# Layer norm, cross-attention with rotary keys, and a routed mixture of experts

A Trainium2 kernel in raw Bass, and a series of changes to it. Each change is traced through the code, then its result is given.

The kernel normalises 1024 tokens in eight tiles of 128, attends each to 64 rotary context keys over 16 heads, and then adds a shared expert and eight of 64 routed experts per token. The tensor engine runs folded projections, scores, transposes and expert products through eight PSUM banks; the scalar engine does exponentials, SiLU and copies, and the vector engine does softmax, routing and gating. GPSIMD scatters each normalised row with its weights into `xe_table` at a computed slot, and later scatter-adds expert outputs into four DRAM tables that are added to `x`. The sync queue loads weights and the gathered rows. Ordering beyond an engine's own program order is by explicit semaphores: counts of completed instructions, and 16 per DMA.

## The inputs

The reference program's inputs, by name, type and shape:

~~~text
x: float32 [4, 256, 256]
ctx_512: float32 [4, 64, 64]
L0_xattn_Wq: float32 [2048, 256]
L0_xattn_w_kc_q: float32 [16, 128, 192]
L0_xattn_w_kc_kv: float32 [16, 128, 64]
L0_xattn_W_qr: float32 [16, 192, 64]
L0_xattn_W_kr: float32 [16, 64, 64]
L0_xattn_Wo: float32 [256, 2048]
L0_ffn_router_weight: float32 [64, 256]
L0_ffn_e_bias: float32 [64]
L0_ffn_w_gate: float32 [64, 256, 88]
L0_ffn_w_up: float32 [64, 256, 88]
L0_ffn_w_down: float32 [64, 88, 256]
L0_ffn_sh_gate: float32 [256, 88]
L0_ffn_sh_up: float32 [256, 88]
L0_ffn_sh_down: float32 [88, 256]
~~~

## The kernel

This version passes the check below. Parts that the changes do not touch are left out, as marked.

~~~python
import concourse.bass as bass
from concourse import mybir
from contextlib import ExitStack
P = 128
BATCH, SEQ, DIM = 4, 256, 256
TOK = BATCH * SEQ
TILES = TOK // P
TPB = SEQ // P
KEYS, DC = 64, 64
HEADS, HK, DQ, RK = 16, 128, 192, 64
PAIRS = HEADS // 2
QC = 2
QP = DQ // QC
CH = DIM // P
EXP, GRP, EPG = 64, 8, 8
TOPG, TOPK, FF = 4, 8, 88
CAP = 128
SCALE = 2.5
EPS = 1e-5
OUTS = 4
WARM = 3
NSUM = 4
TABLE = [m % 4 if m < 48 else m % 3 if m < 60 else m % 2 for m in range(EXP)]
CLOSING = (3, 2, 0, 1)
BIG = 3.0e38
PICKED = 2048.0
FAR = CAP - PICKED
NOROW = 2.0 * EXP * CAP
ROW = DIM + EXP + 4
C_NUM = DIM + EXP
C_IDENT = 0
C_KEY = C_IDENT + P
C_TOK = C_KEY + EXP
C_COS = C_TOK + TILES
C_SIN = C_COS + DC
C_TRI = C_SIN + DC
C_ALL = C_TRI + P
def program(nc, a, out, dbg):
    f32, f16, u32 = mybir.dt.float32, mybir.dt.float16, mybir.dt.uint32
    ALU, ACT, AX = mybir.AluOpType, mybir.ActivationFunctionType, mybir.AxisListType
    ctx = ExitStack()
    with ctx:
        def sb(name, shape, dt=f32):
            return ctx.enter_context(nc.sbuf_tensor(name, shape, dt))
        def sem(name):
            return ctx.enter_context(nc.semaphore(name))
        xe_table = nc.dram_tensor("xe_table", (EXP * CAP, ROW), f32, kind="Internal").ap()
        sums = [nc.dram_tensor(f"sums{s}", (TOK + CAP, DIM), f32, kind="Internal").ap() for s in range(NSUM)]
# ... lines 49 to 51 left out
        hnT = sb("hnT", [P, CH, TOK])
        bd = sb("bd", [P, BATCH, 2, KEYS])
        g_sb = sb("g_sb", [P, CH, BATCH, PAIRS, P])
        v_sb = sb("v_sb", [P, BATCH, PAIRS, DIM])
# ... lines 56 to 59 left out
        def view(base, off, *dims):
            n = 1
            for d in dims:
                n *= d
            ap = base[:, off:off + n]
            if len(dims) == 2:
                ap = ap.rearrange("p (a b) -> p a b", b=dims[1])
            if len(dims) == 3:
                ap = ap.rearrange("p (a b c) -> p a b c", b=dims[1], c=dims[2])
            if len(dims) == 4:
                ap = ap.rearrange("p (a b c d) -> p a b c d", b=dims[1], c=dims[2], d=dims[3])
            return ap
# ... lines 72 to 86 left out
        WG = EPG * CH * 2 * FF
        WD = EPG * DIM
        WSLOTS = 4
# ... lines 90 to 97 left out
        XS = 3
# ... lines 99 to 103 left out
        YS = 4
        ysb = [view(v_flat, 2560 + s * 512, 2, DIM) for s in range(YS)]
        sg_sh = view(v_flat, 4608, 512)
        SLOT = GRP * ROW
        acc = [view(g_flat, 2 * SLOT, TILES, DIM), view(g_flat, SLOT, TILES, DIM), view(g_flat, 0, TILES, DIM),
               view(v_flat, 5120, TILES, DIM)]
        at = [0]
        def take(*dims):
            n = 1
            for d in dims:
                n *= d
            v = view(small, at[0], *dims)
            at[0] += n
            return v
        rmax, rsum = take(2, HEADS), take(2, HEADS)
        stats, mv = take(TILES, 6), take(TILES, 2)
        veps, lnv, rs0, rs1, rstd = take(TILES), take(TILES), take(TILES), take(TILES), take(TILES)
        ebias = take(EXP)
        el, sc = take(EXP), take(EXP)
        s0 = take(EXP + 1)
        pair = take(GRP, EPG * (EPG - 1) // 2)
        gsum = take(2 * GRP)
        top4 = take(2 * 8)
        msk = take(EXP)
        rep = take(EXP + 1)
        top8, key8 = take(8), take(TOPK)
        wsum = take(TILES)
        key, keys = take(EXP), take(EXP)
        shw = view(region, 25536, 2 * CH, FF)
        shd = view(region, 24064, DIM)
        rw = view(region, 25216, CH, EXP)
        pick16 = region[:, 24320:24576].bitcast(f16).rearrange("p (t e) -> p t e", e=EXP)
        assert at[0] <= 2048
        rows8 = sb("rows8", [P, TILES * TOPK], u32)
        ident = const[:, C_IDENT:C_IDENT + P]
        bank = [ctx.enter_context(nc.psum_tensor(f"bank{i}", [P, 512], f32)) for i in range(8)]
        names = ("ld_const ld_x ld_ctx ld_wqr0 ld_wqr1 ld_wkr ld_wkcq0 ld_wkcq1 ld_wq0 ld_wq1 ld_wkv ld_wo ld_router ld_sh ld_empty "
                 "wkr_zero filled zeroed ctx_roped bd_zero zero_ok num_ok prep_mm prep_act prep_dve stats1 rstd1 hn1 "
                 "scores nmax expd probs pt pt_sb attn x_ok stats2 rstd2 hn2 "
                 "hn2T hn2T_sb logits elog pick slot_read rows weights spread "
                 "sh_gu sh_act sh_h sh_dn sh_added "
                 "tx xt_ok gu silu h th ht_ok dn y_ok "
                 "added outd d_chain a_chain small_ok").split()
        S = {n: sem(n) for n in names}
        s_w = [sem(f"ld_expert{s}") for s in range(WSLOTS)]
        s_xe = [[sem(f"ld_rows{s}_{pr}") for pr in range(4)] for s in range(XS)]
        s_sum = [sem(f"summed{s}") for s in range(NSUM)]
        s_acc = [[sem(f"ld_sums{s}_{q}") for q in range(OUTS)] for s in range(NSUM)]
        def sums_after(m, s):
            return 16 * TABLE[:max(m, 0)].count(s)
        block = ctx.enter_context(nc.Block())
        TPV = 2 * PAIRS
        items = ([("A", n) for n in range(2)] + [("K", 0)] + [("E", n) for n in range(2)]
# ... lines 157 to 159 left out
        NI = len(items)
        NV = NI - 4 - TPV
        bank_of = [n % 8 if n < NV else 4 + (n - NV) % 4 for n in range(NI)]
        by_act = [n < 13 or n % 2 == 0 for n, it in enumerate(items[:NV])]
        by_act += [j % 3 == 0 for j in range(4 + TPV)]
        def out_by(n):
            a = sum(by_act[:n + 1])
            return a, n + 1 - a
        def move_out(eng, kind, j, n, copy, done):
            b = bank[bank_of[n]]
            if kind == "K":
                eng.wait_ge(S["bd_zero"], 1)
                src = b[:, 0:256].rearrange("p (b k) -> p b k", b=BATCH)
                copy(bd[0:DC, :, 0, :], src[0:DC])
                copy(bd[DC:P, :, 1, :], src[DC:P]).then_inc(done, 1)
            if kind == "A":
                copy(a_sb[:, 4 * j:4 * j + 4, :], b[:, :].rearrange("p (a k) -> p a k", a=4)).then_inc(done, 1)
# ... lines 177 to 191 left out
        def _(sp):
            for j in range(2):
# ... lines 194 to 196 left out
                if j == 0:
                    sp.dma_start(ctx_sb[:, :, :], a["ctx"]).then_inc(S["ld_ctx"], 16)
                    sp.dma_start(const[:, :], a["const"]).then_inc(S["ld_const"], 16)
            sp.wait_ge(S["wkr_zero"], 1)
            for h2 in range(2):
                hs = slice(h2 * RK, (h2 + 1) * RK)
                sp.dma_start(wkr[hs, :, h2, :], a["wkr"][hs]).then_inc(S["ld_wkr"], 16)
            for j in range(2):
                hs = slice(8 * j, 8 * j + 8)
# ... lines 206 to 214 left out
            for i in range(EPG):
                sp.dma_start(xe_table[i * GRP * CAP:(i + 1) * GRP * CAP, :].rearrange("(s g) m -> s g m", g=GRP),
                             empty.unsqueeze(1).to_broadcast([P, GRP, ROW])).then_inc(S["filled"], 16)
            sp.wait_ge(S["zero_ok"], 1)
            for s in range(NSUM):
                sp.dma_start(sums[s].rearrange("(t p) m -> p t m", p=P),
                             zeros.unsqueeze(1).to_broadcast([P, TILES + 1, DIM])).then_inc(S["zeroed"], 16)
            def load_weights(n):
                i, pr = n // 4, n % 4
                s, gs = i % WSLOTS, slice(2 * pr, 2 * pr + 2)
                sp.dma_start(wgu_sb[s][:, gs], a["wgu"][i, :, gs]).then_inc(s_w[s], 16)
                sp.dma_start(wdn_sb[s][0:FF, gs], a["wdn"][i, :, gs]).then_inc(s_w[s], 16)
            def load_rows(n):
                i, pr = n // 4, n % 4
                gs = slice(2 * pr, 2 * pr + 2)
                src = xe_table[i * GRP * CAP:(i + 1) * GRP * CAP, :].rearrange("(s g) m -> s g m", g=GRP)
                sp.dma_start(xe[i % XS][:, gs, :], src[:, gs, :]).then_inc(s_xe[i % XS][pr], 16)
            sp.wait_ge(S["prep_mm"], NI)
            sp.dma_start(shd[0:FF, :], a["shd"]).then_inc(S["ld_sh"], 16)
            for n in range(3 * 4):
                load_weights(n)
            sp.wait_ge(S["attn"], TILES)
            for n in range(3 * 4, 4 * 4):
                load_weights(n)
            sp.wait_ge(S["spread"], 16 * TILES * TOPK)
            for n in range(4 * XS):
                load_rows(n)
            LAG = 3
# ... lines 243 to 265 left out
        def _(pe):
            mm, tr = nc.tensor.matmul, nc.tensor.transpose
            def settle(n):
                act, dve = out_by(n)
                pe.wait_ge(S["prep_act"], act)
                if dve:
                    pe.wait_ge(S["prep_dve"], dve)
            def scores(t):
                if t >= 2:
                    pe.wait_ge(S["expd"], t - 1)
                for half in range(2):
                    if t == 0:
                        settle(NV - 5 if half == 0 else NV - 1)
                    for c in range(CH):
                        last = mm(bank[2 * (t % 2) + half][:, :], hnT[:, c, t * P:(t + 1) * P],
                                  g_sb[:, c, t // TPB, 4 * half:4 * half + 4, :].rearrange("p a b -> p (a b)"),
                                  start=(c == 0), stop=(c == CH - 1))
                last.then_inc(S["scores"], 1)
            pe.wait_ge(S["bd_zero"], 1)
            for w in range(WARM):
                mm(bank[0][:, :], bd[:, 0].rearrange("p h k -> p (h k)"), bd[:, :, :, :].rearrange("p b h k -> p (b h k)"),
                   start=True, stop=True)
            seen = set()
            for n, (kind, j) in enumerate(items):
                b = bank[bank_of[n]]
                if n == NV:
                    scores(0)
                if n == NV + 8:
                    scores(1)
                if n >= 8:
                    settle(n - 8 if n < NV else max(n - 4, NV - 1))
                first = kind not in seen
                seen.add(kind)
                if kind == "K":
                    pe.wait_ge(S["ctx_roped"], 1)
                    pe.wait_ge(S["ld_const"], 16)
                    for c in range(2):
                        last = tr(b[:, c * P:(c + 1) * P], kvr[:, c, :], ident)
                if kind == "A":
                    pe.wait_ge(S[f"ld_wqr{j}"], 16)
                    pe.wait_ge(S[f"ld_wkcq{j}"], 16)
                    for q in range(4):
                        for c in range(QC):
                            for h2 in range(2):
                                h = 8 * j + 2 * q + h2
                                last = mm(b[h2 * RK:(h2 + 1) * RK, q * HK:(q + 1) * HK], wqr[0:QP, h, c, :],
                                          wkcq[0:QP, h, c, :], start=(c == 0), stop=(c == QC - 1))
                if kind == "E":
# ... lines 314 to 316 left out
                    for q in range(4):
                        p = 4 * j + q
                        last = mm(b[:, q * P:(q + 1) * P], a_sb[:, p, :], wkr[:, p, :, :].rearrange("p a d -> p (a d)"),
                                  start=True, stop=True)
                if kind == "C":
                    settle(items.index(("E", j // 2)))
                    pe.wait_ge(S[f"ld_wq{j // 2}"], 16)
                    for q in range(2):
                        for h2 in range(2):
                            h = 4 * j + 2 * q + h2
                            last = mm(b[h2 * DC:(h2 + 1) * DC, q * DIM:(q + 1) * DIM], e_sb[:, h, :], wq[:, h, :],
                                      start=True, stop=True)
                if kind == "F":
# ... lines 330 to 337 left out
                if kind == "H":
                    pe.wait_ge(S["hn1"], 2 * j + 2)
                    for q in range(2):
                        for c in range(CH):
# ... lines 342 to 348 left out
                if kind == "V":
                    p, bp = j // 2, j % 2
                    for q in range(2):
                        last = mm(b[:, q * DIM:(q + 1) * DIM],
                                  bd[:, 2 * bp + q, :, :].rearrange("p h k -> p (h k)"),
                                  f_sb[:, p, :], start=True, stop=True)
                last.then_inc(S["prep_mm"], 1)
            def turn_probs(t):
                pe.wait_ge(S["probs"], t + 1)
                if t:
                    pe.wait_ge(S["pt_sb"], 2 * t)
                for half in range(2):
                    if t == 0:
                        settle(NI - 4 + half)
                    for q in range(4):
                        p = 4 * half + q
                        last = tr(bank[4 + half][:, q * P:(q + 1) * P], p_sb[:, t % 2, p * P:(p + 1) * P], ident)
                    last.then_inc(S["pt"], 1)
            def attend(t, half):
                if half == 0 and t:
                    pe.wait_ge(S["x_ok"], t)
                if half == 0 and t >= 3:
                    pe.wait_ge(S["slot_read"], t - 2)
                if t == 0:
                    settle(NI - 1)
                pe.wait_ge(S["pt_sb"], 2 * t + 1 + half)
                for p in range(4 * half, 4 * half + 4):
                    last = mm(bank[6][:, 0:DIM], pt_sb[:, t % 2, p, :], v_sb[:, t // TPB, p, :],
                              start=(p == 0), stop=(p == PAIRS - 1))
                return last
            turned, routed = [0], [0]
            def bank7_read():
                if turned[0]:
                    pe.wait_ge(S["hn2T_sb"], turned[0])
                if routed[0]:
                    pe.wait_ge(S["elog"], routed[0])
            def turn_hn2(t):
                pe.wait_ge(S["hn2"], t + 1)
                bank7_read()
                for c in range(CH):
                    last = tr(bank[7][:, c * P:(c + 1) * P], hn[:, t, c * P:(c + 1) * P], ident)
                last.then_inc(S["hn2T"], 1)
                turned[0] = t + 1
            def route_logits(t):
                bank7_read()
                if t == 0:
                    pe.wait_ge(S["ld_router"], 32)
                for c in range(CH):
                    last = mm(bank[7][:, 256:256 + EXP], hnT[:, c, t * P:(t + 1) * P], rw[:, c, :],
                              start=(c == 0), stop=(c == CH - 1))
                last.then_inc(S["logits"], 1)
                routed[0] = t + 1
            def slot_numbers(t):
                pe.wait_ge(S["pick"], t + 1)
                if t >= TILES - 2:
                    pe.wait_ge(S["slot_read"], t)
                    pe.wait_ge(S["x_ok"], TILES)
                o = bank[6][:, 256:256 + EXP]
                last = mm(o, near16[:, :], pick16[:, t, :], start=True, stop=(t == 0))
                for q in range(t):
                    last = mm(o, ones16[:, :], pick16[:, q, :], start=False, stop=(q == t - 1))
                return last
            def shared_gate_up(half):
                if half == 0:
                    pe.wait_ge(S["ld_sh"], 32)
                    pe.wait_ge(S["expd"], TILES)
                pe.wait_ge(S["hn2T_sb"], 4 * half + 4)
                for gu in range(2):
                    for c in range(CH):
                        last = mm(bank[2 * half + gu][0:FF, :], shw[:, gu * CH + c, :],
                                  hnT[:, c, half * 512:(half + 1) * 512], start=(c == 0), stop=(c == CH - 1))
                last.then_inc(S["sh_gu"], 1)
# ... lines 421 to 450 left out
            def turn_rows(n):
                i, pr = n // 4, n % 4
                pe.wait_ge(s_xe[i % XS][pr], 16 * (i // XS + 1))
                if n >= 2:
                    pe.wait_ge(S["xt_ok"], n - 1)
                for q in range(2):
                    for c in range(CH):
                        last = tr(bank[n % 2][:, (q * CH + c) * P:(q * CH + c + 1) * P],
                                  xe[i % XS][:, 2 * pr + q, c * P:(c + 1) * P], ident)
                last.then_inc(S["tx"], 1)
            def gate_up(n):
                i, pr = n // 4, n % 4
                if pr == 0:
                    pe.wait_ge(s_w[i % WSLOTS], 16 * EPG * (i // WSLOTS + 1))
                pe.wait_ge(S["xt_ok"], n + 1)
                if n >= 2:
                    pe.wait_ge(S["h"], n - 1)
                for q in range(2):
                    for c in range(CH):
                        last = mm(bank[2 + n % 2][:, q * 2 * FF:(q + 1) * 2 * FF], xt[n % 2][:, q, c, :],
                                  wgu_sb[i % WSLOTS][:, 2 * pr + q, c, :], start=(c == 0), stop=(c == CH - 1))
                last.then_inc(S["gu"], 1)
            def turn_hidden(n):
                pe.wait_ge(S["h"], n + 1)
                if n >= 2:
                    pe.wait_ge(S["ht_ok"], n - 1)
                for q in range(2):
                    last = tr(bank[4 + n % 2][0:FF, q * CAP:(q + 1) * CAP], hw[n % 2][:, q, :], ident)
                last.then_inc(S["th"], 1)
            def down(n):
                i, pr = n // 4, n % 4
                pe.wait_ge(S["ht_ok"], n + 1)
                if n >= 2:
                    pe.wait_ge(S["y_ok"], n - 1)
                for q in range(2):
                    last = mm(bank[6 + n % 2][:, q * DIM:(q + 1) * DIM], ht[n % 2][0:FF, q, :],
                              wdn_sb[i % WSLOTS][0:FF, 2 * pr + q, :], start=True, stop=True)
                last.then_inc(S["dn"], 1)
            pe.wait_ge(S["sh_added"], TILES // 2)
            pe.wait_ge(S["slot_read"], TILES)
            NP = EXP // 2
            for n in range(NP + 3):
                if n < NP:
                    turn_rows(n)
                if 2 <= n < NP + 2:
                    turn_hidden(n - 2)
                if 1 <= n < NP + 1:
                    gate_up(n - 1)
                if n >= 3:
                    down(n - 3)
        @block.scalar
        def _(act):
            A = nc.scalar.activation
            nc.scalar.preload_act_table_set("natural_log_exp_and_others")
            def copy_out(o, i):
                return A(o, i, ACT.Copy)
            def rsqrt_seed(ts, ready, n, done):
                act.wait_ge(ready, n)
                A(lnv[:, ts], veps[:, ts], ACT.Ln, scale=-2.0).then_inc(S["a_chain"], 1)
                act.wait_ge(S["a_chain"], n)
                A(rs0[:, ts], lnv[:, ts], ACT.Exp, scale=-0.5).then_inc(done, 1)
            def exp_scores(t, h0=0, h1=HEADS):
                if h0 == 0:
                    act.wait_ge(S["nmax"], t + 1)
                    if t >= 2:
                        act.wait_ge(S["pt"], 2 * (t - 1))
                for h in range(h0, h1):
                    last = A(p_sb[:, t % 2, h * KEYS:(h + 1) * KEYS],
                             bank[2 * (t % 2) + h // 8][:, h % 8 * KEYS:(h % 8 + 1) * KEYS], ACT.Exp,
                             bias=rmax[:, t % 2, h:h + 1], accum_out=rsum[:, t % 2, h:h + 1])
                if h1 == HEADS:
                    last.then_inc(S["expd"], 1)
            for n, (kind, j) in enumerate(items):
                if n == 11:
                    rsqrt_seed(slice(0, TILES), S["stats1"], 1, S["rstd1"])
                if by_act[n]:
                    act.wait_ge(S["prep_mm"], n + 1)
                    move_out(act, kind, j, n, copy_out, S["prep_act"])
                if n >= NV and by_act[n]:
                    q = (n - NV) // 3
                    if q < 6:
                        exp_scores(q // 4, 4 * (q % 4), 4 * (q % 4) + 4)
            exp_scores(1, 8)
            for t in range(TILES + 1):
                if t < TILES:
# ... lines 536 to 544 left out
                    act.wait_ge(S["a_chain"], t + 1)
                    A(rs0[:, t - 1:t], lnv[:, t - 1:t], ACT.Exp, scale=-0.5).then_inc(S["rstd2"], 1)
                if t >= 1:
                    act.wait_ge(S["hn2T"], t)
                    act.wait_ge(S["scores"], t)
                    A(hnT[:, :, (t - 1) * P:t * P], bank[7][:, 0:DIM].rearrange("p (c q) -> p c q", c=CH),
                      ACT.Copy).then_inc(S["hn2T_sb"], 1)
                if t + 2 < TILES:
                    exp_scores(t + 2, 0, 8)
                if t >= 1:
                    act.wait_ge(S["logits"], t)
                    if t >= 2:
                        act.wait_ge(S["pick"], t - 1)
                    A(el, bank[7][:, 256:256 + EXP], ACT.Exp, scale=-1.0).then_inc(S["elog"], 1)
                if t + 2 < TILES:
                    exp_scores(t + 2, 8, 16)
            for half in range(2):
                act.wait_ge(S["sh_gu"], half + 1)
                if half:
                    act.wait_ge(S["sh_h"], half)
                A(sg_sh[0:FF, :], bank[2 * half][0:FF, :], ACT.Silu).then_inc(S["sh_act"], 1)
            def rows_out(n):
                act.wait_ge(S["tx"], n + 1)
                if n >= 2:
                    act.wait_ge(S["gu"], n - 1)
                A(xt[n % 2], bank[n % 2][:, :].rearrange("p (q c s) -> p q c s", q=2, c=CH),
                  ACT.Copy).then_inc(S["xt_ok"], 1)
            def hidden_out(n):
                act.wait_ge(S["th"], n + 1)
                if n >= 2:
                    act.wait_ge(S["dn"], n - 1)
                A(ht[n % 2][0:FF], bank[4 + n % 2][0:FF, 0:2 * CAP].rearrange("p (q s) -> p q s", q=2),
                  ACT.Copy).then_inc(S["ht_ok"], 1)
            def silu(n):
                act.wait_ge(S["gu"], n + 1)
                if n >= 2:
                    act.wait_ge(S["h"], n - 1)
                A(sg[n % 2], bank[2 + n % 2][:, 0:4 * FF].rearrange("p (q u f) -> p q u f", q=2, u=2)[:, :, 0, :],
                  ACT.Silu).then_inc(S["silu"], 1)
            NP = EXP // 2
# ... lines 585 to 590 left out
                    silu(n - 1)
        @block.vector
        def _(dve):
            V = nc.vector
            n_chain = [0]
            def then(ins):
                n_chain[0] += 1
                ins.then_inc(S["d_chain"], 1)
                dve.wait_ge(S["d_chain"], n_chain[0])
            def mark(ins):
                n_chain[0] += 1
                ins.then_inc(S["d_chain"], 1)
                return n_chain[0]
            def after(value):
                dve.wait_ge(S["d_chain"], value)
            V.memset(bd[:, :, :, :], 0.0).then_inc(S["bd_zero"], 1)
            V.memset(wkr, 0.0).then_inc(S["wkr_zero"], 1)
            V.memset(zeros, 0.0).then_inc(S["zero_ok"], 1)
            V.memset(ones16[:, :], 1.0)
            V.memset(hn[:, :, C_NUM:ROW], 0.0)
            V.memset(top4, BIG)
            V.memset(s0[:, EXP:EXP + 1], 1e-20)
            V.memset(rep[:, EXP:EXP + 1], -BIG)
            then(V.memset(gsum, BIG))
            dve.wait_ge(S["ld_ctx"], 16)
            dve.wait_ge(S["ld_const"], 16)
            V.tensor_copy(near16[:, :], const[:, C_TRI:C_TRI + P])
            V.tensor_copy(hn[:, :, C_NUM].bitcast(u32), const[:, C_TOK:C_TOK + TILES])
            cosv, sinv = const[:, C_COS:C_COS + DC], const[:, C_SIN:C_SIN + DC]
            hd = DC // 2
            for c in range(2):
                V.tensor_tensor(kvt[:, c, 0:hd], ctx_sb[:, c, hd:DC], sinv[:, 0:hd], ALU.mult)
                V.tensor_tensor(kvt[:, c, hd:DC], ctx_sb[:, c, 0:hd], sinv[:, hd:DC], ALU.mult)
                then(V.tensor_tensor(kvr[:, c, 0:DC], ctx_sb[:, c, :], cosv, ALU.mult))
                then(V.tensor_tensor(kvr[:, c, 0:DC], kvr[:, c, 0:DC], kvt[:, c, :], ALU.add))
                last = V.tensor_copy(kvr[:, c, DC:2 * DC], kvr[:, c, 0:DC])
            last.then_inc(S["ctx_roped"], 1)
            def ln_stats(t):
                then(V.bn_stats(stats[:, t, :], x[:, t, :]))
                return V.bn_aggr(mv[:, t, :], stats[:, t, :])
            def refine(ts):
                then(V.tensor_tensor(rs1[:, ts], rs0[:, ts], veps[:, ts], ALU.mult))
                then(V.tensor_tensor(rs1[:, ts], rs1[:, ts], rs0[:, ts], ALU.mult))
                then(V.scalar_tensor_tensor(rstd[:, ts], rs1[:, ts], 1.5, rs0[:, ts], ALU.add, ALU.mult))
            dve.wait_ge(S["ld_x"], 16)
            for t in range(TILES):
                last = ln_stats(t)
            then(last)
            V.tensor_scalar(veps, mv[:, :, 1], EPS, -0.5, ALU.add, ALU.mult).then_inc(S["stats1"], 1)
            dve.wait_ge(S["rstd1"], 1)
            refine(slice(0, TILES))
            for t in range(TILES):
                V.tensor_scalar(hn[:, t, 0:DIM], x[:, t, :], mv[:, t, 0:1], rstd[:, t:t + 1],
                                ALU.subtract, ALU.mult).then_inc(S["hn1"], 1)
            def softmax_max(t, half):
                if half == 0:
                    dve.wait_ge(S["scores"], t + 1)
                    if t >= 2:
                        dve.wait_ge(S["expd"], t - 1)
                last = V.tensor_reduce(rmax[:, t % 2, 8 * half:8 * half + 8],
                                       bank[2 * (t % 2) + half][:, :].rearrange("p (h k) -> p h k", h=8),
                                       AX.X, ALU.max, negate=True)
                if half == 1:
                    last.then_inc(S["nmax"], 1)
            heads = p_sb.rearrange("p b (h k) -> p b h k", h=HEADS)
            for n, (kind, j) in enumerate(items):
                if not by_act[n]:
                    dve.wait_ge(S["prep_mm"], n + 1)
                    move_out(dve, kind, j, n, V.tensor_copy, S["prep_dve"])
                if n == NV:
                    softmax_max(0, 0)
                    softmax_max(0, 1)
                if n == NV + 13:
                    dve.wait_ge(S["expd"], 1)
                    then(V.reciprocal(rsum[:, 0, :], rsum[:, 0, :]))
                    V.tensor_tensor(heads[:, 0], heads[:, 0],
                                    rsum[:, 0, :].unsqueeze(2).to_broadcast([P, HEADS, KEYS]),
                                    ALU.mult).then_inc(S["probs"], 1)
                if n == NV + 8:
                    softmax_max(1, 0)
                    softmax_max(1, 1)
            for t in range(TILES + 3):
                at1 = t - 1 if 1 <= t <= TILES else None
                pk = t - 2 if 2 <= t < TILES + 2 else None
                pl = t - 3 if t >= 3 else None
                nm = t + 1 if t + 1 < TILES else None
                mx = t + 2 if t + 2 < TILES else None
                if t:
                    dve.wait_ge(S["attn"], t)
                if pl is not None:
                    num = bank[6][:, 256:256 + EXP]
                    q = mark(V.scalar_tensor_tensor(key, num, -float(GRP), const[:, C_KEY:C_KEY + EXP],
                                                    ALU.mult, ALU.add))
                if at1 is not None:
                    V.tensor_tensor(x[:, at1, :], x[:, at1, :], bank[6][:, 0:DIM], ALU.add).then_inc(S["x_ok"], 1)
                if pl is not None:
                    after(q)
                    V.scalar_tensor_tensor(keys, num, FAR, key, ALU.is_lt, ALU.mult).then_inc(S["slot_read"], 1)
                if at1 is not None:
                    dve.wait_ge(S["x_ok"], at1 + 1)
                    a1 = mark(V.bn_stats(stats[:, at1, :], x[:, at1, :]))
                if pl is not None:
                    dve.wait_ge(S["slot_read"], pl + 1)
                    q = mark(V.max(key8, keys))
                if at1 is not None:
                    after(a1)
                    a1 = mark(V.bn_aggr(mv[:, at1, :], stats[:, at1, :]))
                if pl is not None:
                    after(q)
                    V.tensor_scalar(rows8[:, pl * TOPK:(pl + 1) * TOPK], key8, -1.0, NOROW, ALU.mult, ALU.add
                                    ).then_inc(S["rows"], 1)
                if at1 is not None:
                    after(a1)
                    V.tensor_scalar(veps[:, at1:at1 + 1], mv[:, at1, 1:2], EPS, -0.5, ALU.add, ALU.mult
                                    ).then_inc(S["stats2"], 1)
                if pk is not None:
                    dve.wait_ge(S["elog"], pk + 1)
                    p = mark(V.tensor_scalar_add(s0[:, 0:EXP], el, 1.0))
                if pk is not None:
                    after(p)
                    p = mark(V.reciprocal(s0[:, 0:EXP], s0[:, 0:EXP]))
                if pk is not None:
                    after(p)
                    p = mark(V.tensor_tensor(sc, s0[:, 0:EXP], ebias, ALU.add))
                if pk is not None:
                    after(p)
                    g = sc.rearrange("p (g e) -> p g e", g=GRP)
                    o = 0
                    for d in range(1, EPG):
                        last = V.tensor_tensor(pair[:, :, o:o + EPG - d], g[:, :, 0:EPG - d], g[:, :, d:EPG], ALU.add)
                        o += EPG - d
                    p = mark(last)
                if nm is not None:
                    dve.wait_ge(S["expd"], nm + 1)
                    n = mark(V.reciprocal(rsum[:, nm % 2, :], rsum[:, nm % 2, :]))
                if pk is not None:
                    after(p)
                    p = mark(V.tensor_reduce(gsum[:, 0:GRP], pair, AX.X, ALU.max))
                if nm is not None:
                    after(n)
                    V.tensor_tensor(heads[:, nm % 2], heads[:, nm % 2],
                                    rsum[:, nm % 2, :].unsqueeze(2).to_broadcast([P, HEADS, KEYS]),
                                    ALU.mult).then_inc(S["probs"], 1)
                if at1 is not None:
                    dve.wait_ge(S["rstd2"], at1 + 1)
                    ts = slice(at1, at1 + 1)
                    a1 = mark(V.scalar_tensor_tensor(rs1[:, ts], rs0[:, ts], veps[:, ts], rs0[:, ts],
# ... lines 738 to 748 left out
                if at1 is not None:
                    after(a1)
                    V.tensor_scalar(hn[:, at1, 0:DIM], x[:, at1, :], mv[:, at1, 0:1], rstd[:, at1:at1 + 1],
                                    ALU.subtract, ALU.mult).then_inc(S["hn2"], 1)
                if pk is not None:
                    after(p)
# ... lines 755 to 767 left out
                if pk is not None:
                    after(p)
                    V.tensor_single_scalar(pick16[:, pk, :], rep[:, 0:EXP], -BIG, ALU.is_equal).then_inc(S["pick"], 1)
                    then(V.scalar_tensor_tensor(s0, rep, -BIG, s0, ALU.is_equal, ALU.mult,
                                                accum_out=wsum[:, pk:pk + 1]))
                    then(V.reciprocal(wsum[:, pk:pk + 1], wsum[:, pk:pk + 1]))
                    V.tensor_scalar(hn[:, pk, DIM:DIM + EXP], s0[:, 0:EXP], wsum[:, pk:pk + 1], SCALE,
                                    ALU.mult, ALU.mult).then_inc(S["weights"], 1)
            for half in range(2):
                dve.wait_ge(S["sh_act"], half + 1)
                V.tensor_tensor(h_sh[0:FF, half * 512:(half + 1) * 512], sg_sh[0:FF, :], bank[2 * half + 1][0:FF, :],
                                ALU.mult).then_inc(S["sh_h"], 1)
            for j in range(TILES // 2):
                dve.wait_ge(S["sh_dn"], j + 1)
                b = bank[(4, 5, 2, 3)[j]]
                V.tensor_tensor(x[:, 2 * j:2 * j + 2, :], x[:, 2 * j:2 * j + 2, :],
                                b[:, :].rearrange("p (t m) -> p t m", t=2), ALU.add).then_inc(S["sh_added"], 1)
            def hidden(n):
                i, pr = n // 4, n % 4
                dve.wait_ge(S["silu"], n + 1)
                if n >= 2:
                    dve.wait_ge(S["th"], n - 1)
                for q in range(2):
                    g = 2 * pr + q
                    last = V.scalar_tensor_tensor(
                        hw[n % 2][:, q, :], sg[n % 2][:, q, :],
                        xe[i % XS][:, g, DIM + GRP * g + i:DIM + GRP * g + i + 1],
                        bank[2 + n % 2][:, (2 * q + 1) * FF:(2 * q + 2) * FF], ALU.mult, ALU.mult)
                last.then_inc(S["h"], 1)
            def y_out(n):
                dve.wait_ge(S["dn"], n + 1)
                for s in range(NSUM):
                    if sums_after(2 * (n - YS + 1), s) > 0:
                        dve.wait_ge(s_sum[s], sums_after(2 * (n - YS + 1), s))
                V.tensor_copy(ysb[n % YS], bank[6 + n % 2][:, :].rearrange("p (q m) -> p q m", q=2)
                              ).then_inc(S["y_ok"], 1)
            def add_sums(k, q):
                s, ts = CLOSING[k], slice(q * TILES // OUTS, (q + 1) * TILES // OUTS)
                dve.wait_ge(s_acc[s][q], 16)
                if k:
                    dve.wait_ge(S["added"], (k - 1) * OUTS + q + 1)
                V.tensor_tensor(x[:, ts, :], x[:, ts, :], acc[s][:, ts, :], ALU.add).then_inc(S["added"], 1)
            NP = EXP // 2
# ... lines 811 to 814 left out
                    y_out(n - 3)
                q = n - (NP + 3 - OUTS)
                if q >= 0:
                    add_sums(0, q)
            for k in range(1, NSUM):
                for q in range(OUTS):
                    add_sums(k, q)
        @block.gpsimd
        def _(pool):
            G = nc.gpsimd
            pool.wait_ge(S["filled"], 16 * EPG)
            for t in range(TILES):
                pool.wait_ge(S["rows"], t + 1)
                pool.wait_ge(S["weights"], t + 1)
                for m in range(t * TOPK, (t + 1) * TOPK):
                    G.indirect_dma_start(
                        out=xe_table[:, :], out_offset=bass.IndirectOffsetOnAxis(ap=rows8[:, m:m + 1], axis=0),
                        in_=hn[:, t, :], in_offset=None,
                        bounds_check=EXP * CAP - 1, oob_is_err=False).then_inc(S["spread"], 16)
            pool.wait_ge(S["zeroed"], 16 * NSUM)
            for n in range(EXP // 2):
                i, pr = n // 4, n % 4
                pool.wait_ge(S["y_ok"], n + 1)
                for q in range(2):
                    m = 2 * n + q
                    s = TABLE[m]
                    if sums_after(m, s):
                        pool.wait_ge(s_sum[s], sums_after(m, s))
                    G.indirect_dma_start(
                        out=sums[s][:, :],
                        out_offset=bass.IndirectOffsetOnAxis(
                            ap=xe[i % XS][:, 2 * pr + q, C_NUM:C_NUM + 1].bitcast(u32), axis=0),
                        in_=ysb[n % YS][:, q, :], in_offset=None, compute_op=ALU.add).then_inc(s_sum[s], 16)
def constants():
# ... lines 849 to 854 left out
    inv = (1.0 / np.float32(10000.0) ** (np.arange(0, DC, 2, dtype=np.float32) / np.float32(DC))).astype(np.float32)
    fr = np.arange(KEYS, dtype=np.float32)[:, None] * inv[None, :]
    cos, sin = np.repeat(np.cos(fr), 2, -1), np.repeat(np.sin(fr), 2, -1)
    sin[:, :DC // 2] *= -1.0
    c[:, C_COS:C_COS + DC] = np.tile(cos, (P // KEYS, 1))
    c[:, C_SIN:C_SIN + DC] = np.tile(sin, (P // KEYS, 1))
    c[:, C_TRI:C_TRI + P] = np.triu(np.ones((P, P)), 1) - PICKED * np.eye(P)
    return c
def empty_row():
    import numpy as np
    r = np.zeros((P, ROW), np.float32)
    r[:, C_NUM] = (TOK + np.arange(P)).astype(np.uint32).view(np.float32)
    return r
def kernel(**inputs):
# ... lines 869 to 872 left out
    def pack(w):
        e, r, c = w.shape
        return w.reshape(GRP, EPG, r // P, P, c).transpose(1, 3, 0, 2, 4)
    gate, up = pack(v["ffn_w_gate"]), pack(v["ffn_w_up"])
    d = {
# ... lines 878 to 888 left out
        "ebias": np.tile(v["ffn_e_bias"].reshape(1, EXP), (P, 1)),
# ... lines 890 to 896 left out
    for name, arr in d.items():
        arr = np.ascontiguousarray(arr)
        arrays[f"in_{name}"] = arr
        aps[name] = nc.dram_tensor(f"in_{name}", arr.shape, mybir.dt.float32, kind="ExternalInput").ap()
    out = nc.dram_tensor("out", (TOK, DIM), mybir.dt.float32, kind="ExternalOutput").ap()
# ... lines 902 to 905 left out
~~~

## The check

Each version is built for the chip and then run in the instruction-level simulator with its race detector on. The run must end, and the outputs must be finite and agree with the reference within bounds. A version can fail by a data race (a PSUM bank conflict among them), a semaphore race, a deadlock, NaN or inf, wrong values, a read of memory that it has not written, or a refusal by the build. The simulator fills memory that was never written with NaN and refuses most reads of bytes that still belong to an earlier tile.

## Change 1, to the kernel above

~~~diff
--- before.py
+++ after.py
@@ -281,10 +281,12 @@
                                   g_sb[:, c, t // TPB, 4 * half:4 * half + 4, :].rearrange("p a b -> p (a b)"),
                                   start=(c == 0), stop=(c == CH - 1))
                 last.then_inc(S["scores"], 1)
+            def warm(count):
+                for w in range(count):
+                    mm(bank[0][:, :], bd[:, 0].rearrange("p h k -> p (h k)"),
+                       bd[:, :, :, :].rearrange("p b h k -> p (b h k)"), start=True, stop=True)
             pe.wait_ge(S["bd_zero"], 1)
-            for w in range(WARM):
-                mm(bank[0][:, :], bd[:, 0].rearrange("p h k -> p (h k)"), bd[:, :, :, :].rearrange("p b h k -> p (b h k)"),
-                   start=True, stop=True)
+            warm(WARM)
             seen = set()
             for n, (kind, j) in enumerate(items):
                 b = bank[bank_of[n]]
@@ -488,6 +490,8 @@
                 last.then_inc(S["dn"], 1)
             pe.wait_ge(S["sh_added"], TILES // 2)
             pe.wait_ge(S["slot_read"], TILES)
+            pe.wait_ge(S["spread"], 16 * (TILES * TOPK - 8))
+            warm(9)
             NP = EXP // 2
             for n in range(NP + 3):
                 if n < NP:
~~~

The change moves the opening matmuls into a helper, `warm`, and calls it again before the expert loop, with nine matmuls into `bank[0]` after a wait for `spread` to reach `16 * (TILES * TOPK - 8)`. Two things are to be checked: whether every earlier reader of `bank[0]` has finished when `warm(9)` writes it, and whether that value of `spread` is well defined with several scatters in flight.

`shared_gate_up(0)` writes `bank[0]`, and the scalar engine reads it with `A(sg_sh[0:FF, :], bank[2 * half][0:FF, :], ACT.Silu)`. The vector engine passes `dve.wait_ge(S["sh_act"], half + 1)` for both halves before its four `sh_added` additions, and `pe.wait_ge(S["sh_added"], TILES // 2)` asks for all four. Score readers lie behind the older `pe.wait_ge(S["expd"], TILES)`. `turn_rows(0)` follows on the same engine, whose matmuls complete in program order. The bank is free.

The GPSIMD loop issues 64 scatters, each with `.then_inc(S["spread"], 16)`. GPSIMD waits on `filled` before the loop and on `rows` and `weights` in it, never on `spread`, so the scatters can be in flight together. The new wait asks for 16 * 56 = 896 out of 1024.

The Trainium skill, "DMA: Bandwidth & Descriptors", states that a DMA's engines post their increments independently, so a later DMA's early ones can fill the count. Thus 896 may be any 56 scatters or parts of all 64. On a chip nothing is harmed, since `warm(9)` touches only `bd` and `bank[0]`, but the detector refuses a wait whose value names no definite set.

Verdict: it fails with a semaphore race.

Result: the version failed with a semaphore race.

~~~text
SemaphoreRace: PE (I-938) waits for semaphore $147 spread >= 896, which can be met by Pool (I-3177) (incremented it to 16), Pool (I-3180) (incremented it to 32), Pool (I-3183) (incremented it to 48), Pool (I-3186) (incremented it to 64), Pool (I-3189) (incremented it to 80), Pool (I-3192) (incremented it to 96), Pool (I-3195) (incremented it to 112), Pool (I-3198) (incremented it to 128), Pool (I-3203) (incremented it to 144), Pool (I-3206) (incremented it to 160), Pool (I-3209) (incremented it to 176), Pool (I-3212) (incremented it to 192), Pool (I-3215) (incremented it to 208), Pool (I-3218) (incremented it to 224), Pool (I-3221) (incremented it to 240), Pool (I-3224) (incremented it to 256), Pool (I-3229) (incremented it to 272), Pool (I-3232) (incremented it to 288), Pool (I-3235) (incremented it to 304), Pool (I-3238) (incremented it to 320), Pool (I-3241) (incremented it to 336), Pool (I-3244) (incremented it to 352), Pool (I-3247) (incremented it to 368), Pool (I-3250) (incremented it to 384), Pool (I-3255) (incremented it to 400), Pool (I-3258) (incremented it to 416), Pool (I-3261) (incremented it to 432), Pool (I-3264) (incremented it to 448), Pool (I-3267) (incremented it to 464), Pool (I-3270) (incremented it to 480), Pool (I-3273) (incremented it to 496), Pool (I-327 [cut]
~~~

## Change 2, to the kernel above

~~~diff
--- before.py
+++ after.py
@@ -128,6 +128,7 @@
         rep = take(EXP + 1)
         top8, key8 = take(8), take(TOPK)
         wsum = take(TILES)
+        mark_sb = take(1)
         key, keys = take(EXP), take(EXP)
         shw = view(region, 25536, 2 * CH, FF)
         shd = view(region, 24064, DIM)
@@ -138,7 +139,7 @@
         ident = const[:, C_IDENT:C_IDENT + P]
         bank = [ctx.enter_context(nc.psum_tensor(f"bank{i}", [P, 512], f32)) for i in range(8)]
         names = ("ld_const ld_x ld_ctx ld_wqr0 ld_wqr1 ld_wkr ld_wkcq0 ld_wkcq1 ld_wq0 ld_wq1 ld_wkv ld_wo ld_router ld_sh ld_empty "
-                 "wkr_zero filled zeroed ctx_roped bd_zero zero_ok num_ok prep_mm prep_act prep_dve stats1 rstd1 hn1 "
+                 "wkr_zero near_spread filled zeroed ctx_roped bd_zero zero_ok num_ok prep_mm prep_act prep_dve stats1 rstd1 hn1 "
                  "scores nmax expd probs pt pt_sb attn x_ok stats2 rstd2 hn2 "
                  "hn2T hn2T_sb logits elog pick slot_read rows weights spread "
                  "sh_gu sh_act sh_h sh_dn sh_added "
@@ -281,10 +282,12 @@
                                   g_sb[:, c, t // TPB, 4 * half:4 * half + 4, :].rearrange("p a b -> p (a b)"),
                                   start=(c == 0), stop=(c == CH - 1))
                 last.then_inc(S["scores"], 1)
+            def warm(count):
+                for w in range(count):
+                    mm(bank[0][:, :], bd[:, 0].rearrange("p h k -> p (h k)"),
+                       bd[:, :, :, :].rearrange("p b h k -> p (b h k)"), start=True, stop=True)
             pe.wait_ge(S["bd_zero"], 1)
-            for w in range(WARM):
-                mm(bank[0][:, :], bd[:, 0].rearrange("p h k -> p (h k)"), bd[:, :, :, :].rearrange("p b h k -> p (b h k)"),
-                   start=True, stop=True)
+            warm(3)
             seen = set()
             for n, (kind, j) in enumerate(items):
                 b = bank[bank_of[n]]
@@ -488,6 +491,8 @@
                 last.then_inc(S["dn"], 1)
             pe.wait_ge(S["sh_added"], TILES // 2)
             pe.wait_ge(S["slot_read"], TILES)
+            pe.wait_ge(S["near_spread"], 1)
+            warm(9)
             NP = EXP // 2
             for n in range(NP + 3):
                 if n < NP:
@@ -827,6 +832,8 @@
                 pool.wait_ge(S["rows"], t + 1)
                 pool.wait_ge(S["weights"], t + 1)
                 for m in range(t * TOPK, (t + 1) * TOPK):
+                    if m == TILES * TOPK - 5:
+                        G.memset(mark_sb, 0.0).then_inc(S["near_spread"], 1)
                     G.indirect_dma_start(
                         out=xe_table[:, :], out_offset=bass.IndirectOffsetOnAxis(ap=rows8[:, m:m + 1], axis=0),
                         in_=hn[:, t, :], in_offset=None,
~~~

The change adds a GPSIMD memset of a new one-column view, `mark_sb`, that signals `near_spread` inside the scatter loop, and has the tensor engine wait for it before nine further `warm` matmuls. Two things are to be checked: whether the bytes of `mark_sb` are shared with no other live data in `small`, and whether `bank[0]` has no pending reader when `warm(9)` overwrites it.

`take` only moves `at[0]` forward. The views up to `wsum` use 834 columns, so `mark_sb` is column 834, `key` is 835 to 898 and `keys` is 899 to 962. The total of 963 stays under the asserted 2048. The memset is the only printed access to `mark_sb`, so its bytes are its own.

`near_spread` gets one increment, from the memset at `m == 59`, which the loop meets once, at `t` = 7. The wait asks for 1, so one engine instruction satisfies it. GPSIMD reaches it after `rows` and `weights` stand at 8; the vector engine signals both in its tile loop, before any `sh_added`, so no circle forms.

`bank[0]` was last read by the SiLU of half 0. The vector engine waits for `sh_act` at 1 and 2 before its four additions, and the tensor engine waits for `sh_added` at 4, so that read is complete. No printed line writes `bd` after preparation. `turn_rows(0)` then overwrites the bank on the same engine, in program order, and `rows_out(0)` reads only after `tx` reaches 1.

Verdict: it passes the check.

Result: the version passed the check.

## Change 3, on top of change 2

~~~diff
--- before.py
+++ after.py
@@ -18,7 +18,6 @@
 SCALE = 2.5
 EPS = 1e-5
 OUTS = 4
-WARM = 3
 NSUM = 4
 TABLE = [m % 4 if m < 48 else m % 3 if m < 60 else m % 2 for m in range(EXP)]
 CLOSING = (3, 2, 0, 1)
@@ -562,7 +561,7 @@
                         act.wait_ge(S["pick"], t - 1)
                     A(el, bank[7][:, 256:256 + EXP], ACT.Exp, scale=-1.0).then_inc(S["elog"], 1)
                 if t + 2 < TILES:
-                    exp_scores(t + 2, 8, 16)
+                    exp_scores(t + 2, 12, 16)
             for half in range(2):
                 act.wait_ge(S["sh_gu"], half + 1)
                 if half:
@@ -608,8 +607,8 @@
                 return n_chain[0]
             def after(value):
                 dve.wait_ge(S["d_chain"], value)
+            V.memset(wkr, 0.0).then_inc(S["wkr_zero"], 1)
             V.memset(bd[:, :, :, :], 0.0).then_inc(S["bd_zero"], 1)
-            V.memset(wkr, 0.0).then_inc(S["wkr_zero"], 1)
             V.memset(zeros, 0.0).then_inc(S["zero_ok"], 1)
             V.memset(ones16[:, :], 1.0)
             V.memset(hn[:, :, C_NUM:ROW], 0.0)
@@ -657,7 +656,6 @@
                                        AX.X, ALU.max, negate=True)
                 if half == 1:
                     last.then_inc(S["nmax"], 1)
-            heads = p_sb.rearrange("p b (h k) -> p b h k", h=HEADS)
             for n, (kind, j) in enumerate(items):
                 if not by_act[n]:
                     dve.wait_ge(S["prep_mm"], n + 1)
@@ -665,15 +663,14 @@
                 if n == NV:
                     softmax_max(0, 0)
                     softmax_max(0, 1)
-                if n == NV + 13:
-                    dve.wait_ge(S["expd"], 1)
-                    then(V.reciprocal(rsum[:, 0, :], rsum[:, 0, :]))
-                    V.tensor_tensor(heads[:, 0], heads[:, 0],
-                                    rsum[:, 0, :].unsqueeze(2).to_broadcast([P, HEADS, KEYS]),
-                                    ALU.mult).then_inc(S["probs"], 1)
-                if n == NV + 8:
+                if n == NV + 4:
                     softmax_max(1, 0)
                     softmax_max(1, 1)
+            heads = p_sb.rearrange("p b (h k) -> p b h k", h=HEADS)
+            dve.wait_ge(S["expd"], 1)
+            then(V.reciprocal(rsum[:, 0, :], rsum[:, 0, :]))
+            V.tensor_tensor(heads[:, 0], heads[:, 0], rsum[:, 0, :].unsqueeze(2).to_broadcast([P, HEADS, KEYS]),
+                            ALU.mult).then_inc(S["probs"], 1)
             for t in range(TILES + 3):
                 at1 = t - 1 if 1 <= t <= TILES else None
                 pk = t - 2 if 2 <= t < TILES + 2 else None
@@ -691,6 +688,9 @@
                 if pl is not None:
                     after(q)
                     V.scalar_tensor_tensor(keys, num, FAR, key, ALU.is_lt, ALU.mult).then_inc(S["slot_read"], 1)
+                if pk is not None:
+                    dve.wait_ge(S["elog"], pk + 1)
+                    p = mark(V.tensor_scalar_add(s0[:, 0:EXP], el, 1.0))
                 if at1 is not None:
                     dve.wait_ge(S["x_ok"], at1 + 1)
                     a1 = mark(V.bn_stats(stats[:, at1, :], x[:, at1, :]))
~~~

The change alters the last `exp_scores` call's head range, reorders two memsets, moves the `softmax_max` calls for tile 1 and the first normalisation, and adds an earlier `s0` computation. Two things are to be checked: whether `scores(1)` can issue without any result the vector engine produces after its wait at `NV + 4`, and whether the `exp_scores` calls write every head of `p_sb` and `rsum` for each tile.

The tensor engine calls `scores(1)` at `n == NV + 8`, before that item's own `settle`. The item in front, `NV + 7`, settles `NV + 3`; the vector engine's copies from `NV` up to there are `NV + 1` and `NV + 2`, both ahead of its wait at `NV + 4`. `scores(1)` itself waits for neither `expd` nor `settle`, because `t` is 1. The moved maximum closes no circle.

Tiles 0 and 1 get all 16 heads in the preparation loop and `exp_scores(1, 8)`. Each of tiles 2 to 7 gets `exp_scores(t + 2, 0, 8)` and now `exp_scores(t + 2, 12, 16)`. Heads 8 to 11 are never written for them, yet `h1 == HEADS` still increments `expd`, so every wait passes.

For those heads, tile 2 finds in `p_sb` slot 0 the normalised probabilities of tile 0, and in `rsum` the reciprocal 1/S. The vector engine inverts that back to S and multiplies, restoring unnormalised exponentials of another tile's scores. Tile 3 does the same in slot 1. `attend` sums them through pairs 4 and 5 into `bank[6]`, which the vector engine adds to `x`, so the output is wrong.

Verdict: it gives wrong values.

Result: the version gave wrong values.

~~~text
output 0 (4, 256, 256): relative error 2.808e+00 (under 2e-2 is asked for); farthest at (1, 138, 95): -39.30458068847656 for -0.7563033699989319
~~~

## Change 4, on top of change 2

~~~diff
--- before.py
+++ after.py
@@ -18,7 +18,6 @@
 SCALE = 2.5
 EPS = 1e-5
 OUTS = 4
-WARM = 3
 NSUM = 4
 TABLE = [m % 4 if m < 48 else m % 3 if m < 60 else m % 2 for m in range(EXP)]
 CLOSING = (3, 2, 0, 1)
@@ -491,8 +490,8 @@
                 last.then_inc(S["dn"], 1)
             pe.wait_ge(S["sh_added"], TILES // 2)
             pe.wait_ge(S["slot_read"], TILES)
-            pe.wait_ge(S["near_spread"], 1)
-            warm(9)
+            pe.wait_ge(S["spread"], 16 * (TILES * TOPK - 8))
+            warm(8)
             NP = EXP // 2
             for n in range(NP + 3):
                 if n < NP:
@@ -832,7 +831,7 @@
                 pool.wait_ge(S["rows"], t + 1)
                 pool.wait_ge(S["weights"], t + 1)
                 for m in range(t * TOPK, (t + 1) * TOPK):
-                    if m == TILES * TOPK - 5:
+                    if m == TILES * TOPK - 6:
                         G.memset(mark_sb, 0.0).then_inc(S["near_spread"], 1)
                     G.indirect_dma_start(
                         out=xe_table[:, :], out_offset=bass.IndirectOffsetOnAxis(ap=rows8[:, m:m + 1], axis=0),
~~~

The change replaces the tensor engine's `near_spread` wait with one for `spread` at `16 * (TILES * TOPK - 8)`, runs eight `warm` matmuls, moves the `mark_sb` memset one scatter earlier, and deletes `WARM`. Two things are to be checked: whether the `spread` threshold identifies a definite set of finished scatters, and whether the matmuls of `warm(8)` are ordered against all other accesses to `bank[0]`.

In the GPSIMD loop each of `TILES * TOPK` = 64 scatters carries `.then_inc(S["spread"], 16)`. GPSIMD waits for `filled` once before the loop and for `rows` and `weights` per tile; none of these says that an earlier scatter has landed. All 64 share one semaphore, and the tensor engine now waits for 16 * 56 = 896 of 1024.

The Trainium skill, "DMA: Bandwidth & Descriptors", describes increments posted separately by each DMA engine, with no order across engines. A sum of 896 can be 56 complete scatters, a different 56, or all 64 incomplete. The threshold identifies no set, and the race detector refuses the wait. Moving the memset to `m == 58` does not bear on it, as `near_spread` no longer has a waiter.

`bank[0]` itself is ordered: `sh_added` at 4 follows both `sh_act` waits, hence the SiLU read, and `turn_rows(0)` comes later on the same engine. `warm(8)` reads only `bd`, and the sync queue still waits for the full 1024 before `load_rows`, so a chip would compute correctly. The wait breaks the check's semaphore rule alone.

Verdict: it fails with a semaphore race.

Result: the version failed with a semaphore race.

~~~text
SemaphoreRace: PE (I-938) waits for semaphore $148 spread >= 896, which can be met by Pool (I-3176) (incremented it to 16), Pool (I-3179) (incremented it to 32), Pool (I-3182) (incremented it to 48), Pool (I-3185) (incremented it to 64), Pool (I-3188) (incremented it to 80), Pool (I-3191) (incremented it to 96), Pool (I-3194) (incremented it to 112), Pool (I-3197) (incremented it to 128), Pool (I-3202) (incremented it to 144), Pool (I-3205) (incremented it to 160), Pool (I-3208) (incremented it to 176), Pool (I-3211) (incremented it to 192), Pool (I-3214) (incremented it to 208), Pool (I-3217) (incremented it to 224), Pool (I-3220) (incremented it to 240), Pool (I-3223) (incremented it to 256), Pool (I-3228) (incremented it to 272), Pool (I-3231) (incremented it to 288), Pool (I-3234) (incremented it to 304), Pool (I-3237) (incremented it to 320), Pool (I-3240) (incremented it to 336), Pool (I-3243) (incremented it to 352), Pool (I-3246) (incremented it to 368), Pool (I-3249) (incremented it to 384), Pool (I-3254) (incremented it to 400), Pool (I-3257) (incremented it to 416), Pool (I-3260) (incremented it to 432), Pool (I-3263) (incremented it to 448), Pool (I-3266) (incremented it to 464), Pool (I-3269) (incremented it to 480), Pool (I-3272) (incremented it to 496), Pool (I-327 [cut]
~~~

## Change 5, on top of change 2

~~~diff
--- before.py
+++ after.py
@@ -18,7 +18,6 @@
 SCALE = 2.5
 EPS = 1e-5
 OUTS = 4
-WARM = 3
 NSUM = 4
 TABLE = [m % 4 if m < 48 else m % 3 if m < 60 else m % 2 for m in range(EXP)]
 CLOSING = (3, 2, 0, 1)
@@ -491,8 +490,6 @@
                 last.then_inc(S["dn"], 1)
             pe.wait_ge(S["sh_added"], TILES // 2)
             pe.wait_ge(S["slot_read"], TILES)
-            pe.wait_ge(S["near_spread"], 1)
-            warm(9)
             NP = EXP // 2
             for n in range(NP + 3):
                 if n < NP:
@@ -832,7 +829,7 @@
                 pool.wait_ge(S["rows"], t + 1)
                 pool.wait_ge(S["weights"], t + 1)
                 for m in range(t * TOPK, (t + 1) * TOPK):
-                    if m == TILES * TOPK - 5:
+                    if m == TILES * TOPK - 6:
                         G.memset(mark_sb, 0.0).then_inc(S["near_spread"], 1)
                     G.indirect_dma_start(
                         out=xe_table[:, :], out_offset=bass.IndirectOffsetOnAxis(ap=rows8[:, m:m + 1], axis=0),
~~~

The change removes the tensor engine's wait on `near_spread` and the nine `warm` matmuls before the expert loop, moves the `mark_sb` memset one scatter earlier, and deletes `WARM`. Two things are to be checked: whether the remaining waits order `turn_rows` after the scatters into `xe_table` and the earlier reads of `bank[0]`, and whether the memset of `mark_sb` conflicts with no other access to `small`.

`turn_rows(0)` waits for `s_xe[0][0]` at 16, which the sync queue's `load_rows(0)` increments. That queue first passes `sp.wait_ge(S["spread"], 16 * TILES * TOPK)`. The 64 scatters add 16 each, so 1024 is the whole sum and can be met only when every scatter has landed. The removed tensor-engine wait was no part of this path.

For `bank[0]`, the last earlier reader is the SiLU of half 0. The vector engine waits for `sh_act` at 1 and 2 before its additions, and `pe.wait_ge(S["sh_added"], TILES // 2)` needs all four of them, so the read is over when `turn_rows(0)` writes. The removed `warm(9)` left values that nothing read.

`mark_sb` is column 834 of `small`: the views before it take 834 columns, and `key` starts at 835. The memset is its only printed access. It now runs at `m == 58`, again once, at `t` = 7, between two scatters that use `rows8`, `hn` and `xe_table`. It increments `near_spread`, on which no engine waits any longer, so no instruction depends on its place.

Verdict: it passes the check.

Result: the version passed the check.

## Change 6, on top of change 5

~~~diff
--- before.py
+++ after.py
@@ -490,6 +490,8 @@
                 last.then_inc(S["dn"], 1)
             pe.wait_ge(S["sh_added"], TILES // 2)
             pe.wait_ge(S["slot_read"], TILES)
+            pe.wait_ge(S["spread"], 16 * (TILES * TOPK - 6))
+            warm(6)
             NP = EXP // 2
             for n in range(NP + 3):
                 if n < NP:
~~~

The change makes the tensor engine wait for `spread` to reach `16 * (TILES * TOPK - 6)` and then run six `warm` matmuls into `bank[0]` before the expert loop. Two things are to be checked: whether `bank[0]` and `bd` are free of conflicting accesses while `warm(6)` runs, and whether `spread` can reach that value in only one way, whatever order the scatters complete in.

`warm(6)` reads `bd`, whose printed writers are the opening memset and the copies of item `K`, all in preparation. It writes `bank[0]`, last read by the SiLU of half 0. The vector engine's four `sh_added` additions come after its waits for `sh_act` at 1 and 2, and the tensor engine waits for 4, so the read is finished. `turn_rows(0)` follows on the tensor engine, whose matmuls complete in order. Neither buffer conflicts.

`spread` receives 16 from each of 64 scatters, 1024 in all. The new wait asks for 16 * 58 = 928. Between scatters GPSIMD waits only for `rows` and `weights`, so nothing makes one scatter land before the next is issued.

By the Trainium skill, "DMA: Bandwidth & Descriptors", a semaphore counts DMA engines that finish independently, and DMAs in flight on it mix their counts. Any six scatters, or fractions of more, can be the missing 96. The value is reached in many ways, which the detector refuses. A chip would take no harm: `warm(6)` uses nothing scattered, and the sync queue waits for 1024 before `load_rows`.

Verdict: it fails with a semaphore race.

Result: the version failed with a semaphore race.

~~~text
SemaphoreRace: PE (I-938) waits for semaphore $148 spread >= 928, which can be met by Pool (I-3174) (incremented it to 16), Pool (I-3177) (incremented it to 32), Pool (I-3180) (incremented it to 48), Pool (I-3183) (incremented it to 64), Pool (I-3186) (incremented it to 80), Pool (I-3189) (incremented it to 96), Pool (I-3192) (incremented it to 112), Pool (I-3195) (incremented it to 128), Pool (I-3200) (incremented it to 144), Pool (I-3203) (incremented it to 160), Pool (I-3206) (incremented it to 176), Pool (I-3209) (incremented it to 192), Pool (I-3212) (incremented it to 208), Pool (I-3215) (incremented it to 224), Pool (I-3218) (incremented it to 240), Pool (I-3221) (incremented it to 256), Pool (I-3226) (incremented it to 272), Pool (I-3229) (incremented it to 288), Pool (I-3232) (incremented it to 304), Pool (I-3235) (incremented it to 320), Pool (I-3238) (incremented it to 336), Pool (I-3241) (incremented it to 352), Pool (I-3244) (incremented it to 368), Pool (I-3247) (incremented it to 384), Pool (I-3252) (incremented it to 400), Pool (I-3255) (incremented it to 416), Pool (I-3258) (incremented it to 432), Pool (I-3261) (incremented it to 448), Pool (I-3264) (incremented it to 464), Pool (I-3267) (incremented it to 480), Pool (I-3270) (incremented it to 496), Pool (I-327 [cut]
~~~
